# A change to a kernel

A Trainium2 kernel in Tile. Each change is traced through the code before it is run; then its result is given, and at the end why.

## The inputs

From the reference program:

~~~python
kernel_name = 'mk_gnn_preln_d1_gnn_r8_e1dc40'
_drawn_inputs = setup_inputs
def setup_inputs(seed: int=0):
    np.random.seed(seed)
    _w = jnp.asarray
    def _rec_inputs():
        import jax
        import jax.numpy as jnp
        _gk = jax.random.key(seed)
        x = -0.000202 + 1 * jax.random.normal(jax.random.fold_in(_gk, 1), (12500, 128), jnp.float32)
        src = jax.random.randint(jax.random.fold_in(_gk, 2), (200000,), 0, 12500, jnp.int32)
        dst = jax.random.randint(jax.random.fold_in(_gk, 3), (200000,), 0, 12500, jnp.int32)
        _o = jnp.argsort(dst, stable=True)
        src = src[_o]
        dst = dst[_o]
        edge_attr_128 = -8.16379e-05 + 0.999858 * jax.random.normal(jax.random.fold_in(_gk, 12), (200000, 128), jnp.float32)
        edge_weight = jax.random.uniform(jax.random.fold_in(_gk, 13), (200000,), jnp.float32, 0.0, 0.999998)
        return (x, src, dst, edge_attr_128, edge_weight)
    x, src, dst, edge_attr_128, edge_weight = _rec_inputs()
    def _L0_gnn_setup():
        import jax, jax.numpy as jnp
        import numpy as np
        N_NODES = 6250
        N_EDGES = 100000
        D = 128
        EPS = 1e-12
        key = jax.random.key(seed)
        ks = jax.random.split(key, 12)
        s = 1.0 / np.sqrt(D)
        return {'node_features': jax.random.normal(ks[0], (N_NODES, D), jnp.float32), 'edge_features': jax.random.normal(ks[1], (N_EDGES, D), jnp.float32), 'src': jax.random.randint(ks[2], (N_EDGES,), 0, N_NODES, jnp.int32), 'dst': jax.random.randint(ks[3], (N_EDGES,), 0, N_NODES, jnp.int32), 'edge_weight_raw': jax.random.uniform(ks[4], (N_EDGES,), jnp.float32), 'W_pool': jax.random.normal(ks[5], (D, D), jnp.float32) * s, 'b_pool': jnp.zeros((D,), jnp.float32), 'W1_self': jax.random.normal(ks[6], (D, D), jnp.float32) * s, 'W1_neigh': jax.random.normal(ks[7], (D, D), jnp.float32) * s, 'b1': jnp.zeros((D,), jnp.float32), 'W2_self': jax.random.normal(ks[8], (D, D), jnp.float32) * s, 'W2_neigh': jax.random.normal(ks[9], (D, D), jnp.float32) * s, 'b2': jnp.zeros((D,), jnp.float32)}
    _L0_gnn_all = _L0_gnn_setup()
    _L0_gnn_in = {k: v for k, v in _L0_gnn_all.items() if k in ('W_pool', 'b_pool', 'W1_self', 'W1_neigh', 'b1', 'W2_self', 'W2_neigh', 'b2')}
    del _L0_gnn_all
    return {'x': x, 'src': src, 'dst': dst, 'edge_attr_128': edge_attr_128, 'edge_weight': edge_weight, 'L0_gnn_W_pool': _L0_gnn_in['W_pool'], 'L0_gnn_b_pool': _L0_gnn_in['b_pool'], 'L0_gnn_W1_self': _L0_gnn_in['W1_self'], 'L0_gnn_W1_neigh': _L0_gnn_in['W1_neigh'], 'L0_gnn_b1': _L0_gnn_in['b1'], 'L0_gnn_W2_self': _L0_gnn_in['W2_self'], 'L0_gnn_W2_neigh': _L0_gnn_in['W2_neigh'], 'L0_gnn_b2': _L0_gnn_in['b2']}
def setup_inputs(seed=0):
    import zlib
    import numpy as np
    out = dict(_drawn_inputs(seed))
    spreads = {'L0_gnn_b_pool': (0.0, 0.8), 'L0_gnn_b1': (0.0, 0.8), 'L0_gnn_b2': (0.0, 0.1)}
    factors = {'edge_weight': 8.0, 'L0_gnn_W_pool': 8.0, 'L0_gnn_W1_neigh': 8.0, 'L0_gnn_W2_neigh': 8.0}
    for name, (base, spread) in spreads.items():
        noise = np.random.default_rng([zlib.crc32(name.encode()), seed]).standard_normal(out[name].shape)
        drawn = base * np.exp(spread * noise) if base else spread * noise
        out[name] = jnp.asarray(drawn.astype(out[name].dtype))
    for name, factor in factors.items():
        out[name] = (out[name] * factor).astype(out[name].dtype)
    return out
~~~

## The kernel

This version passes the check below. Parts that the changes do not touch are left out, as marked.

~~~python
from contextlib import ExitStack
import concourse.bass as bass
import concourse.tile as tile
from concourse import mybir
from concourse._compat import with_exitstack
F32 = mybir.dt.float32
BF16 = mybir.dt.bfloat16
I16 = mybir.dt.int16
I32 = mybir.dt.int32
U8 = mybir.dt.uint8
AF = mybir.ActivationFunctionType
OP = mybir.AluOpType
AX = mybir.AxisListType
PSUM = bass.MemoryType.PSUM
DRAM = bass.MemoryType.DRAM
P = 128
D = 128
G = 512
Q = 4
LW = 48
LAG = 4
NEG = -3.0e38
LN_EPS = 1e-5
TINY = 1e-12
PAST = 1 << 20
SLOW_B = 64
BL = 8
XC = 8
FIRST = 17
RING = 8
LATE = 4
EARLY = 3
WIDE = 18
LESS = 3 * WIDE
MID = 14
LEAST = LESS + 4 * MID
TABLES_AT = (8320, 58688)
BURST = 16
HIGH = 1.0e30
KEPT = 4
PAIR = 2
PART = 24
PART_AT = (0, 1, 9, 17)
ADDED = PART_AT[-1] + PART
SCRATCH = 8192
MORE = 3
REST = 256
LONG_REST = 320
@with_exitstack
def gnn_kernel(ctx, tc, x, src, dst, ew, w_pool, b_pool, w1s, w1n, b1, w2s, w2n, b2, out):
    nc = tc.nc
    N = x.shape[0]
    E = src.shape[0]
    HI = -(-N // P)
    NP = HI * P
    NF = N // P
    GF, TAIL = divmod(E, G)
    NG = GF + 1
    NT = -(-NG // P)
    RHO = N * G / E
    assert GF > LESS and NT == 4 and TAIL > 0 and TAIL % Q == 0 and E % SLOW_B == 0 and D == x.shape[1]
    const = ctx.enter_context(tc.tile_pool(name="const", bufs=1))
    dram = ctx.enter_context(tc.tile_pool(name="dram", bufs=1, space=DRAM))
    feat_d = dram.tile([NP, D], F32, name="feat_d")
    h_d = dram.tile([NP, D], F32, name="h_d")
    keep_d = dram.tile([NT * P, G], BF16, name="keep_d")
    s_d = dram.tile([2, NP], F32, name="s_d")
    at_d = dram.tile([2 * NT * P, G], I32, name="at_d")
    one_way, other_way = (const.tile([P, NP + LW], F32, name=f"way_{i}") for i in range(2))
# ... lines 70 to 72 left out
    srcT = const.tile([P, NT, Q, P], I32)
    ewT = const.tile([P, NT, Q, P], F32)
    w2T = const.tile([P, NT, Q, P], F32)
    locT = const.tile([P, NT, Q, P], BF16)
    lastT = const.tile([P, NT, Q // 2, P], F32)
    invT = const.tile([P, NT, Q // 2, P], F32)
    bases = const.tile([1, NT * P], I32)
    unfit = const.tile([1, 1], I32)
    W = {name: const.tile([P, D], F32, name=f"w_{name}") for name in ("pool", "1s", "1n", "2s", "2n")}
    b1_all, b2_all = (const.tile([P, D], F32, name=f"b_{i}") for i in range(2))
    spare = const.tile([P, LONG_REST], F32)
    bp_all = spare[:, :D]
    near_ones = const.tile([P, 3 * P], F32)
    ident = near_ones[:, P:2 * P]
    cols = const.tile([P, 2, LW], F32)
    both = ExitStack()
    rp = both.enter_context(tc.tile_pool(name="rows", bufs=1))
    gp = both.enter_context(tc.tile_pool(name="eg", bufs=1))
    prep = ExitStack()
    wk = prep.enter_context(tc.tile_pool(name="n0", bufs=2))
    ps = prep.enter_context(tc.tile_pool(name="n0p", bufs=2, space=PSUM))
    prep.enter_context(tc.manual_schedule())
    def node_groups():
        for t0 in range(0, HI, Q):
            yield t0, min(Q, HI - t0)
    def rows_of(a, t0, n):
        whole = min(n, NF - t0)
        if whole > 0:
            yield slice(0, whole), P, a[t0 * P:(t0 + whole) * P, :].rearrange("(q p) d -> p q d", p=P)
        if whole < n:
            yield slice(n - 1, n), N - NF * P, a[NF * P:N, :][:, None, :]
    full = [gp.tile([P, Q, D], F32, name=f"gt{k}") for k in range(RING + MORE)]
# ... lines 105 to 110 left out
    mid = ring[:RING] + ring[RING + 2:RING + 4] + ring[-NT:]
    assert len(ring) == WIDE and len(mid) == MID and FIRST < WIDE
    def buffer(g, wide):
        if not wide:
            return full[g % len(full)]
        if WIDE <= g < WIDE + 3:
            k = g - WIDE
            return (work(f"f{k}").rearrange("p (q d) -> p q d", d=D) if k < 2 else ewT[:, 1])
        h = g if g < WIDE else g - 3
        if h < LESS:
            return ring[h % WIDE]
        return mid[(h - LESS) % MID] if h < LEAST else full[(h - LEAST) % len(full)]
    dr = rp.tile([P, NT, G + 2], I32)
    er = rp.tile([P, NT, G], F32)
# ... lines 125 to 146 left out
    def runs(a, t0, n, q):
        return a[t0 * P:(t0 + n) * P, :].rearrange("(b p q) d -> p b (q d)", p=P, q=q)
    def in_runs(a, q):
        return a.rearrange("p (b q) d -> p b (q d)", q=q)
    def strided(a, t, n):
        t0 = t - t % n
        return a[:, t0 * P:(t0 + n) * P].rearrange("d (p q) -> d q p", q=n)[:, t % n, :]
    def load_x(t0, n):
        n = min(n, HI - t0)
        k = min(n, NF // Q * Q - t0)
        if k > 0:
            nc.sync.dma_start(in_runs(xs[:, t0:t0 + k, :], Q), runs(x, t0, k, Q))
            t0, n = t0 + k, n - k
        if n:
            for q, p, view in rows_of(x, t0, n):
                nc.sync.dma_start(xs[:p, t0 + q.start:t0 + q.stop, :], view)
# ... lines 163 to 171 left out
    bp_col = rp.tile([P, 1], F32)
    nc.sync.dma_start(bp_col, b_pool[:, None])
    b1_col, b2_col = (rp.tile([P, 1], F32, name=f"b{i}_col") for i in (1, 2))
    ones_w = rp.tile([P, P], F32)
    listed = rp.tile([P, P], I32)
# ... lines 177 to 193 left out
    diff = wk.tile([P, 3 * P], F32, bufs=1)
    nc.gpsimd.iota(diff, pattern=[[1, 3 * P]], base=-P, channel_multiplier=-1,
                   allow_small_or_imprecise_dtypes=True)
    nc.gpsimd.iota(cols[:, 0, :], pattern=[[1, LW]], base=0, channel_multiplier=0,
                   allow_small_or_imprecise_dtypes=True)
    nc.gpsimd.iota(cols[:, 1, :], pattern=[[1, LW]], base=1, channel_multiplier=0,
                   allow_small_or_imprecise_dtypes=True)
    need = rp.tile([P, NT], F32)
    nc.gpsimd.iota(need, pattern=[[P, NT]], base=-LAG, channel_multiplier=1,
                   allow_small_or_imprecise_dtypes=True)
    nc.gpsimd.memset(agg1[:, NP:], 0.0)
    nc.vector.tensor_scalar(near_ones, diff, 0.0, None, op0=OP.is_equal)
    shift = {name: near_ones[:, P - at:2 * P - at]
             for name, at in (("up", 1), ("up_wrap", 1 - P), ("down", -1), ("down_wrap", P - 1))}
    nc.vector.tensor_scalar(need, need, RHO, None, op0=OP.mult)
    late_nodes = rp.tile([P, LATE], F32)
    nc.gpsimd.iota(late_nodes, pattern=[[P, LATE]], base=(HI - LATE) * P, channel_multiplier=1,
                   allow_small_or_imprecise_dtypes=True)
    sums = rp.tile([P, NT + 2], F32)
    counts = rp.tile([P, NT + 2], F32)
    heads = rp.tile([P, NT + 2], F32)
    bad = rp.tile([P, NT, 8], F32)
    for tl in (sums, counts, heads):
        nc.vector.memset(tl, 0.0)
    ones_r = rp.tile([P, G], BF16)
    nc.vector.memset(ones_r, 1.0)
    def work(name, n=G, dtype=F32):
        return rp.tile([P, n], dtype, name=f"r_{name}")
    def columns(get, f, n):
        pt = get()
        for j in range(n):
            nc.tensor.transpose(pt[:, j, :], f[:, j * P:(j + 1) * P], ident)
        return pt[:, :n, :]
    def carried(get, a, t, near, wrap, step):
        pe = get()[:, 0, 0:1]
        nc.tensor.matmul(pe, shift[near], a[:, t + 1:t + 2], start=True, stop=False)
        nc.tensor.matmul(pe, shift[wrap], a[:, t + 1 + step:t + 2 + step], start=False, stop=True)
        return pe
    def backwards(a):
        return bass.AP(tensor=a.tensor, offset=a.offset + G - 1, ap=[list(a.ap[0]), [-1, G]])
    def pairs(a):
        return a.rearrange("p (c two) -> p c two", two=2)
    def beside(get, f):
        pt = get().rearrange("p q n -> p (q n)")
        nc.scalar.activation(pt, f, AF.Copy)
        return pt
    def at_pairs(out, f, op):
        nc.vector.tensor_reduce(out, pairs(f), axis=AX.X, op=op)
    def edges1(get, t):
        before, cur, behind = (dr[:, t, i:i + G] for i in range(3))
        begin = work("first", 1)
        nc.vector.tensor_copy(begin, cur[:, 0:1])
        less = work("real", 1)
        nc.vector.tensor_scalar(less, begin, 1.0, None, op0=OP.subtract)
        pn = beside(get, cur)
        yield
        goes = work("goes", dtype=BF16)
        nc.vector.tensor_tensor(goes, pn, before, OP.is_equal)
        keep = work("keep", dtype=BF16)
        nc.vector.tensor_scalar(keep, goes, 1.0, -NEG, op0=OP.subtract, op1=OP.mult)
# ... lines 254 to 261 left out
        pe = get()[0:1, 0, :]
        nc.tensor.matmul(pe, begin, ident, start=True, stop=True)
        yield
        nc.vector.tensor_copy(bases[0:1, t * P:(t + 1) * P], pe)
# ... lines 266 to 275 left out
        yield
        first = work("first", 1)
        nc.vector.tensor_copy(first, pe)
        yield
        pw = beside(get, er[:, t, :])
        yield
        nc.vector.tensor_tensor_scan(pw, goes, pw, first, op0=OP.mult, op1=OP.add)
        yield
        nc.vector.tensor_tensor(er[:, t, :], pw, last, OP.mult)
# ... lines 285 to 301 left out
    def edges2(get, t):
        before, cur, behind = (dr[:, t, i:i + G] for i in range(3))
        begin = work("first", 1)
        nc.vector.tensor_copy(begin, cur[:, 0:1])
        pn = beside(get, cur)
        yield
        goes = work("goes", dtype=BF16)
        nc.vector.tensor_tensor(goes, pn, before, OP.is_equal)
        yield
        last = work("last", dtype=BF16)
        nc.vector.tensor_tensor(last, pn, behind, OP.not_equal)
        yield
        loc = work("f1")
        nc.vector.tensor_scalar(loc, pn, begin, None, op0=OP.subtract)
        yield
        pt = columns(get, loc, Q)
# ... lines 318 to 326 left out
        yield
        first = work("first", 1)
        nc.vector.tensor_copy(first, pe)
        yield
        pc = beside(get, ones_r)
        yield
        nc.vector.tensor_tensor_scan(pc, goes, pc, first, op0=OP.mult, op1=OP.add)
        yield
        fw = work("f0")
# ... lines 336 to 342 left out
    def edges3(get, t):
# ... lines 344 to 346 left out
        stays = work("goes", dtype=BF16)
        nc.vector.tensor_tensor(stays, pn, behind, OP.is_equal)
        yield
        pw = beside(get, er[:, t, :])
# ... lines 351 to 356 left out
        yield
        first = work("first", 1)
        nc.vector.tensor_copy(first, pe)
        yield
        pw = beside(get, er[:, t, :])
        yield
        bw = work("f0")
        nc.vector.tensor_tensor_scan(backwards(bw), backwards(stays), backwards(pw), first,
                                     op0=OP.mult, op1=OP.add)
        yield
# ... lines 367 to 369 left out
    def fitness(get, t):
        before, cur, behind = (dr[:, t, i:i + G] for i in range(3))
        begin = work("first", 1)
        nc.vector.tensor_copy(begin, cur[:, 0:1])
        pn = beside(get, cur)
        yield
# ... lines 376 to 380 left out
        loc = work("f1")
        nc.vector.tensor_scalar(loc, pn, float(N - 1), begin, op0=OP.min, op1=OP.subtract)
        last = work("last", dtype=BF16)
        yield
# ... lines 385 to 392 left out
        for j, at in enumerate(PART_AT):
            c = slice(j * P, (j + 1) * P)
            nc.vector.tensor_scalar(wrong[:, c], pn[:, c], begin, float(at), op0=OP.subtract, op1=OP.is_lt)
        yield
        early = work("early", 1)
        nc.vector.tensor_reduce(early, wrong, axis=AX.X, op=OP.max)
        yield
        one = work("one", 1)
        nc.vector.tensor_tensor(one, before[:, 0:1], behind[:, G - 1:G], OP.is_equal)
        real = work("real", 1)
        nc.vector.tensor_scalar(real, begin, float(PAST), None, op0=OP.is_lt)
        nc.vector.tensor_tensor(bad[:, t, 2:3], one, real, OP.mult)
        nc.vector.tensor_tensor(bad[:, t, 7:8], early, real, OP.mult)
        nc.vector.tensor_tensor(bad[:, t, 3:4], begin, need[:, t:t + 1], OP.is_lt)
        yield
        after = work("after", 1)
        nc.vector.tensor_scalar(after, behind[:, G - 1:G], float(N), begin, op0=OP.min, op1=OP.subtract)
        nc.vector.tensor_scalar(bad[:, t, 5:6], after, float(LW), None, op0=OP.is_gt)
        nc.vector.tensor_tensor(after, begin, before[:, 0:1], OP.subtract)
        nc.vector.tensor_scalar(bad[:, t, 6:7], after, float(LW), None, op0=OP.is_gt)
        yield
        at_pairs(loc[:, :G // 2], last, OP.min)
        yield
        nc.vector.tensor_reduce(bad[:, t, 4:5], loc[:, :G // 2], axis=AX.X, op=OP.max)
    def verdict(get):
        all_bad = work("first", 1)
        nc.vector.tensor_reduce(all_bad, bad, axis=AX.XY, op=OP.max)
        pu = get()[0:1, 0, 0:1]
        nc.tensor.matmul(pu, all_bad, ones_f, start=True, stop=True)
        yield
        nc.vector.tensor_copy(unfit, pu)
    ones_f = rp.tile([P, 1], F32)
    nc.vector.memset(ones_f, 1.0)
    eps = rp.tile([P, 1], F32)
    nc.vector.memset(eps, LN_EPS)
    def pq():
        return ps.tile([P, Q, P], F32, name="pq")
    def sources():
        for t in range(NT):
            f = wk.tile([P, G], F32, name="sf")
# ... lines 433 to 436 left out
            for layer in range(2):
                row = (layer * NT + t) * P
                place = wk.tile([P, G], I32, name="sa")
# ... lines 440 to 443 left out
    def edges_of(g):
        ne = G if g < GF else TAIL
        return *divmod(g, P), ne, [(j, min(P, ne - j * P)) for j in range(-(-ne // P))]
    def gather(gt, table_d, g, only=None, last=None, besides=()):
        t, r, ne, chunks = edges_of(g)
        limit = {} if last is None else dict(bounds_check=last, oob_is_err=False)
        for j, k in chunks if only is None else chunks[only:only + 1]:
            if any(c.j == j and c.takes(g) for c in besides):
                continue
            nc.gpsimd.indirect_dma_start(
                out=gt[:k, j, :], out_offset=None, in_=table_d[:, :],
                in_offset=bass.IndirectOffsetOnAxis(ap=srcT[:k, t, j, r:r + 1], axis=0), **limit)
            if table_d is not x:
                nc.gpsimd.memset(spare[:, :REST], 0.0)
            elif g > 0:
                nc.gpsimd.memset(spare, 0.0)
        return gt
    gts = {}
    raws = {}
    def raw_stats(r):
        mv = rp.tile([P, Q, 2], F32, name="raw_mv", bufs=3)
        for q in range(Q):
            st = rp.tile([P, 6], F32, name="raw_st", bufs=2)
            nc.vector.bn_stats(st, gts[r][:, q, :])
            nc.vector.bn_aggr(mv[:, q, :], st)
        rstd = rp.tile([P, Q], F32, name="raw_rstd", bufs=3)
        nc.scalar.activation(rstd, mv[:, :, 1], AF.Sqrt, bias=eps)
        raws[r] = mv, rstd
    def raw_scale(r):
        mv, rstd = raws[r]
        nc.vector.reciprocal(rstd, rstd)
        off = rp.tile([P, Q], F32, name="raw_off", bufs=3)
        nc.vector.scalar_tensor_tensor(off, mv[:, :, 0], -1.0, rstd, op0=OP.mult, op1=OP.mult)
        raws[r] = off, rstd
    def raw_norm(r):
        off, rstd = raws.pop(r)
        for q in range(Q):
            nc.scalar.activation(gts[r][:, q, :], gts[r][:, q, :], AF.Relu, bias=off[:, q:q + 1],
                                 scale=rstd[:, q:q + 1])
    def raw_columns(get, r):
        pt = raws[r] = get()
        for q in range(Q):
            nc.tensor.transpose(pt[:, q, :], gts[r][:, q, :], ident)
    def raw_back(r):
        nc.scalar.activation(gts[r], raws.pop(r), AF.Copy)
    def raw_product(get, r):
        pf = raws[r] = get()
        nc.tensor.matmul(pf.rearrange("p q n -> p (q n)"), W["pool"],
                         gts[r].rearrange("p q n -> p (q n)"), start=True, stop=True)
    ends = rp.tile([P, 4], F32)
    signs, zero_high = ends[:, 0:1], ends[:, 2:4]
    def sign_tiles(part):
        for k, v in enumerate((-1.0, 1.0)):
            nc.vector.memset(pairs(part)[:, :, k], v)
        for k, v in enumerate((0.0, HIGH)):
            nc.vector.memset(zero_high[:, k:k + 1], v)
        nc.vector.tensor_tensor(part, ident, part, OP.mult)
        nc.vector.tensor_reduce(signs, part, axis=AX.X, op=OP.add)
    first_edges = edges1(pq, 0)
    source_steps = sources()
    rest = load_rest()
    groups = list(node_groups())
    offs, rstds, pts, pfs = ({} for _ in range(4))
    raw_chunks = [(r, j) for r in range(FIRST) for j in range(Q)]
    def split_bias():
        hi, mid = (wk.tile([P, D], BF16, name=f"b_{k}", bufs=1) for k in ("hi", "mid"))
        low, acc = (wk.tile([P, D], F32, name=f"b_{k}", bufs=1) for k in ("low", "acc"))
        nc.vector.tensor_copy(hi, bp_all)
        nc.vector.tensor_tensor(low, bp_all, hi, OP.subtract)
        nc.vector.tensor_copy(mid, low)
        nc.vector.tensor_tensor(low, low, mid, OP.subtract)
        nc.vector.tensor_scalar(acc, hi, ident[:, 0:1], None, op0=OP.mult)
        for k, part in ((1, mid), (2, low)):
            nc.vector.scalar_tensor_tensor(acc, part, ident[:, k:k + 1], acc, op0=OP.mult, op1=OP.add)
        rows = wk.tile([P, Q, D], BF16, name="b_rows", bufs=1)
        nc.vector.tensor_copy(rows, acc[:, None, :].to_broadcast([P, Q, D]))
        return rows
    ws, kts = {}, {}
    def weight_rows(g, w):
        n = edges_of(g)[2]
        ws[g] = w
        nc.sync.dma_start(w[:, :n], ew[None, g * G:g * G + n].to_broadcast([P, n]))
    def keep_rows(g, kt):
        n = min(kt.shape[1], NG - g)
        rows = keep_d[g:g + n, :]
        nc.sync.dma_start(kt[:, :n, :], bass.AP(tensor=rows.tensor, offset=rows.offset,
                                                ap=[[0, P], [G, n], [1, G]]))
        for k in range(n):
            kts[g + k] = kt[:, k, :]
    def clip(g, on_scalar):
        t0, n = groups[g]
        pf = pfs.pop(g)
        fr = wk.tile([P, Q, D], F32, name="fr", bufs=3)
        if on_scalar:
            nc.scalar.activation(fr[:, :n, :], pf[:, :n, :], AF.Relu)
        else:
            nc.vector.tensor_scalar(fr[:, :n, :], pf[:, :n, :], 0.0, None, op0=OP.max)
        nc.sync.dma_start(runs(feat_d, t0, n, n), in_runs(fr[:, :n, :], n))
    for i in range(len(groups) + 3):
        at = [groups[i - k] if 0 <= i - k < len(groups) else None for k in range(3)]
        if at[1]:
            t0, n = at[1]
            rstd = rstds.pop(i - 1)
            nc.vector.reciprocal(rstd, rstd)
            off = wk.tile([P, Q], F32, name="off")
            nc.vector.tensor_tensor(off, offs.pop(i - 1), rstd, OP.mult)
            xn = wk.tile([P, Q, D], F32, name="xn")
            pt = pts[i - 1] = ps.tile([P, Q, P], F32, name="pt")
# ... lines 552 to 555 left out
            if 1 < i < 9:
                nc.gpsimd.memset(xs[:, t0, 0:1], 0.0)
        if 0 <= i - 4 < len(groups) - 2:
            clip(i - 4, i % 4 == 3)
        if at[0]:
            t0, n = at[0]
            mv = wk.tile([P, Q, 2], F32, name="mv")
            if n < Q:
                nc.vector.memset(mv, 1.0)
            for q in range(n):
                st = wk.tile([P, 6], F32, name="st")
                nc.vector.bn_stats(st, xs[:, t0 + q, :])
                nc.vector.bn_aggr(mv[:, q, :], st)
            rstd = rstds[i] = wk.tile([P, Q], F32, name="rstd")
            nc.scalar.activation(rstd, mv[:, :, 1], AF.Sqrt, bias=eps)
            offs[i] = ps.tile([P, Q], F32, name="neg")
            nc.vector.tensor_scalar(offs[i], mv[:, :, 0], -1.0, None, op0=OP.mult)
        if at[2]:
            t0, n = at[2]
            rows = one_way[:, t0 * P:(t0 + n) * P].rearrange("d (p q) -> d q p", q=n)
            nc.scalar.activation(rows if n == Q else h0T[:, t0:t0 + n, :], pts.pop(i - 2)[:, :n, :], AF.Copy)
            pf = pfs[i - 2] = ps.tile([P, Q, D], F32, name="pf")
            nc.tensor.matmul(pf[:, :n, :], ones_r[0:3, :P], bias_rows[0:3, :n, :], start=True, stop=False)
# ... lines 579 to 588 left out
        if i == 3:
            sign_tiles(wk.tile([P, P], F32, name="signed", bufs=1))
# ... lines 591 to 594 left out
        while raw_chunks and 1 <= i <= 17:
            r, j = raw_chunks[0]
            if r >= WIDE - NT and i < 15 or r > WIDE - 3 and i < 17 or i < 9 and len(raw_chunks) <= Q * FIRST - 3 * i:
                break
            gts[r] = gather(buffer(r, True), x, r, only=j)
            raw_chunks.pop(0)
        if i == len(groups) - 1:
            w_first, kt_first = (rp.tile([P, G], F32, name=f"r_f{k}") for k in range(2))
# ... lines 603 to 615 left out
            raw_norm(1)
        if 0 <= k < 3:
            raw_stats(k)
    for steps in (first_edges, rest, source_steps):
        for _ in steps:
            pass
    prep.close()
    def background():
        for t in range(1, NT):
            yield P * t - 2 * KEPT, edges1, t
        for t in range(NT):
            yield NG, edges2, t
        for t in reversed(range(NT)):
            yield NG, edges3, t
        for t in range(NT):
            yield NG, fitness, t
        yield NG, lambda get, t: verdict(get), 0
    class Columns:
        def __init__(self, engine, copy, ahead_of, table, layer, lists, slot, after, lead, j, every, first, end,
                     even=False, within=8):
            self.engine, self.copy, self.ahead_of = engine, copy, ahead_of
            self.table, self.layer, self.at = table.bitcast(U8), layer, TABLES_AT[layer]
            self.lists, self.slot, self.j = lists, slot, j
            self.place, self.held, self.plan = {}, {}, {}
            self.order, self.ready, self.pending = [], set(), None
            while (g := first + int(len(self.place) * every)) < end:
                part = len(self.place) * every % 1 if even else 0
                self.place[g] = len(self.place) % 2
                span = min(every, within)
                begin = g - int(span) - lead
                steps = P // BURST
                assert begin >= 3
                for turn, step in ((begin - 2, self.load), *((g + k, step) for k, step in after)):
                    self.plan.setdefault(turn, []).append((step, g, 0))
                for k in range(steps):
                    turn = begin + int(k * span / steps + part)
                    self.plan.setdefault(turn, []).append((self.fetch, g, k * BURST))
                    self.order.append((g, k * BURST, turn))
        def takes(self, g):
            return g in self.place
        def column(self, at):
            at = at.with_bounds(min_val=self.at, max_val=self.at + 4 * (N - 1), guaranteed_mod_val=0, out_of_modulus=4)
            return self.table[:, bass.ds(at - self.at, 4)].bitcast(F32)
        def load(self, g, _):
            row = self.layer * NT * P + g
            nc.sync.dma_start(self.lists[self.place[g]], at_d[row:row + 1, self.j * P:(self.j + 1) * P])
            self.ready.add(g)
        def places_of(self, g, r):
            _, self.held[g, r] = nc.values_load_multi_w_load_instructions(
                self.lists[self.place[g]][:, r:r + BURST], [self.engine], min_val=self.at,
                max_val=self.at + 4 * (N - 1),
                skip_runtime_bounds_check_because="sources of edges are nodes, as the gathers have it")
        def fetch(self, g, r):
            if (g, r) not in self.held:
                self.places_of(g, r)
            self.copy(self.slot(g), r, [self.column(at) for at in self.held.pop((g, r))])
            now = next(k for k, o in enumerate(self.order) if o[:2] == (g, r))
            for g2, r2, turn in self.order[now + 1:now + 2]:
                if g2 in self.ready:
                    self.pending = g2, r2
                    if self.ahead_of is not None and (not self.ahead_of or turn == self.order[now][2]):
                        self.ahead()
        def ahead(self):
            if self.pending:
                self.places_of(*self.pending)
                self.pending = None
        def fetch_one(self, i):
            left = self.plan.get(i, [])
            for n, (step, g, r) in enumerate(left):
                if step == self.fetch:
                    del left[n]
                    step(g, r)
                    break
        def turn(self, i, *steps):
            for step, g, r in self.plan.get(i, ()):
                if step in steps:
                    step(g, r)
    def lists_of(k):
        return [listed[at:at + 1, :] for at in (64 * k, 64 * k + 32)]
    def by_scalar(out, in_, **scale):
        nc.scalar.activation(out, in_, AF.Copy, **scale)
    def one_by_one(slot, r, columns_read):
        for e, column in enumerate(columns_read, r):
            by_scalar(slot[:, e:e + 1], column)
    def two_by_two(slot, r, columns_read):
        for e in range(0, BURST, 2):
            nc.vector.scalar_tensor_tensor(slot[:, r + e:r + e + 2], zero_high, columns_read[e],
                                           columns_read[e + 1].to_broadcast([P, 2]),
                                           op0=OP.subtract, op1=OP.min)
    def pairs_of(g):
        t, r, ne, _ = edges_of(g)
        return t, r, ne, [(j, min(P, ne // 2 - j * P)) for j in range(-(-ne // (2 * P)))]
    def wide1(t):
        return Q if t < (HI - LATE) // Q * Q else PAIR if t < HI - LATE else 1
    def wide2(t):
        return Q if t < NF // Q * Q else 1
    def turns(wide, behind, least=0):
        out = {}
        g = i = 0
        for n in range(HI):
            while g < NG - 1 and (g + 1 - LAG) * RHO < (n - n % wide(n) + wide(n)) * P:
                g += 1
            i = max(i + 1, g + behind, least)
            out[i] = n
        return out
    held = {}
    def first_of(g):
        return max(0, int((g - LAG) * RHO) - 1)
    def window_at(engine, g):
        if g % BL == 0 or engine not in held:
            lo = g // BL * BL
            _, held[engine] = nc.values_load_multi_w_load_instructions(
                bases[0:1, lo:min(lo + BL, NG)], [engine], min_val=0, max_val=N - 1,
                skip_runtime_bounds_check_because="destinations of edges are nodes, as the gathers have it")
        return held[engine][g % BL]
    own = {}
    def linear(ps, t, n, nT, self_w, neigh_w, bias=None):
        po = own.pop(t, None)
        if po is None:
            po = ps.tile([P, D], F32, name="pn")
            linear_own(po, t, self_w, n)
        if bias is not None:
            nc.tensor.matmul(po, ident, bias, start=False, stop=False)
        nc.tensor.matmul(po, nT, W[neigh_w], start=False, stop=True)
        return po
    def linear_own(po, t, self_w, n=1):
        nc.tensor.matmul(po, strided(turned_to[self_w], t, n), W[self_w], start=True, stop=False)
    together = {}
    def nodes1(wk, ps, t, nT, store=True):
        n = wide1(t) if store else 1
        po = linear(ps, t, n, nT, "1s", "1n")
        yield
        r = wk.tile([P, D], F32, name="r", bufs=2)
        nc.vector.tensor_tensor(r, po, b1_all, OP.add)
        yield
        sq = wk.tile([P, D], F32, name="sq", bufs=1)
        ss = wk.tile([P, 1], F32)
# ... lines 753 to 759 left out
        else:
            if t % n == 0:
                together["h"] = wk.tile([P, n, D], F32, name=f"h{n}", bufs=2)
# ... lines 763 to 770 left out
        ph = ps.tile([P, P], F32, name="pn")
# ... lines 772 to 774 left out
    def flat(a):
        return a.rearrange("p q n -> p (q n)")
    def linear_quad(pn, t, agg, self_w, neigh_w):
        c = slice(t * P, (t + Q) * P)
        po = flat(pn())
        nc.tensor.matmul(po, W[self_w], turned_to[self_w][:, c], start=True, stop=False)
        nc.tensor.matmul(po, W[neigh_w], agg[:, c], start=False, stop=True)
        return po
    def quad1(wk, pn, t):
        po = linear_quad(pn, t, agg1, "1s", "1n")
        yield
        sq = wk.tile([P, G], F32, name="sq4", bufs=1)
        hT = wk.tile([P, G], F32, name="hT4", bufs=1)
# ... lines 788 to 804 left out
        h = wk.tile([P, G], F32, name="sq4", bufs=1).rearrange("p (q d) -> p q d", d=D)
        nc.scalar.activation(h, ph, AF.Copy)
        nc.sync.dma_start(runs(h_d, t, Q, Q), in_runs(h, Q))
    def quad2(wk, pn, t, xr):
        po = linear_quad(pn, t, agg2, "2s", "2n")
        yield
        oT = wk.tile([P, G], F32, name="oT4", bufs=1)
# ... lines 812 to 817 left out
        o = wk.tile([P, Q, D], F32, name="o4", bufs=2)
        nc.vector.tensor_tensor(o, pt, xr, OP.add)
        nc.sync.dma_start(runs(out, t, Q, Q), in_runs(o, Q))
    def x_rows(wk, t, n, bufs):
        xr = wk.tile([P, n, D], F32, name=f"xr{n}", bufs=bufs)
        if n > 1:
            nc.sync.dma_start(in_runs(xr, n), runs(x, t, n, n))
        else:
            (q, p, view), = rows_of(x, t, 1)
            nc.sync.dma_start(xr[:p], view)
        return xr
    def nodes2(wk, ps, t, n, nT, xr):
        po = linear(ps, t, n, nT, "2s", "2n", b2_all)
        yield
        (q, p, view), = rows_of(out, t, 1)
        if t % n == 0:
            together["o"] = wk.tile([P, n, D], F32, name=f"o{n}", bufs=2)
        all_o = together["o"]
        o, xr = all_o[:p, t % n, :], xr[:p, t % n, :]
        nc.vector.scalar_tensor_tensor(o, po[:p, :], 0.0, xr, op0=OP.max, op1=OP.add)
        if n == 1:
            nc.sync.dma_start(view, all_o[:p])
        elif t % n == n - 1:
            nc.sync.dma_start(runs(out, t + 1 - n, n, n), in_runs(all_o, n))
    def stages(steps):
        for _ in steps:
            pass
    with tc.manual_schedule(), tc.tile_pool(name="ew", bufs=3) as wk, \
            tc.tile_pool(name="ep", bufs=3, space=PSUM) as ps:
        jobs = [(due, job(lambda: ps.tile([P, Q, P], F32, name="pq", bufs=1), t)) for due, job, t in background()]
        def side_step():
            while jobs:
                due, steps = jobs[0]
                if next(steps, jobs) is jobs:
                    jobs.pop(0)
                elif i < due:
                    break
        pms, scs, sels, prs, rws, pas = ({} for _ in range(6))
        bycol = []
        for k, engine, copy, j, every, first in ((0, mybir.EngineType.DVE, two_by_two, 1, 6.5, FIRST + 14),):
            def slot(g, j=j):
                return buffer(g, True)[:, j, :]
            def multiplied(g, _, j=j, slot=slot):
                nc.tensor.matmul(pms[g][:, j * P:(j + 1) * P], W["pool"], slot(g), start=True, stop=True)
            def cut(g, _, k=k, j=j):
                part = pms[g][:, j * P:(j + 1) * P]
                for sign, some in ((1.0, part),) if k else ((-1.0, pairs(part)[:, :, 0]), (1.0, pairs(part)[:, :, 1])):
                    nc.scalar.activation(some, some, AF.Relu, bias=bp_col, scale=sign)
            bycol.append(Columns(engine, copy, k == 0, one_way, 0, lists_of(k), slot,
                                 ((0, multiplied), (0, cut)), 1, j, every, first, NG - 1))
            bycol[-1].multiplied, bycol[-1].cut = multiplied, cut
        two_pr = ps.tile([P, 2, Q // 2, D], F32, bufs=1)
        turn = turns(wide1, 6)
        busy = {}
        def keep_tile():
            return wk.tile([P, KEPT, G], BF16, name="kt", bufs=2)
        def begin_node():
            if i in turn:
                n = turn[i]
                if wide1(n) < Q:
                    st = nodes1(wk, ps, n, strided(agg1, n, wide1(n)))
                    next(st)
                    busy[i + 1, 1] = st
                elif n % Q == 0:
                    st = quad1(wk, pn, n)
                    next(st)
                    for k, at in ((1, 1), (2, 2), (3, 1), (4, 3), (5, 6), (6, 7)):
                        busy[i + k, -at] = st
        def due(k):
            return i - k if 0 <= i - k < NG else None
        def window_copy(g):
            if g is not None:
                at = window_at(mybir.EngineType.Activation, g).with_bounds(
                    min_val=first_of(g), max_val=N - 1, guaranteed_mod_val=0, out_of_modulus=1)
                nc.scalar.activation(agg1[:, bass.ds(at, LW)], pas.pop(g), AF.Copy)
        def node_stage(k):
            if (i, k) in busy:
                st = busy.pop((i, k))
                next(st, None)
                if 0 < k < 5:
                    busy[i + 1, k + 1] = st
            if k > 0:
                node_stage(-k)
        def pq():
            return ps.tile([P, Q, P], F32, name="pq", bufs=1)
        def pn():
            return ps.tile([P, Q, P], F32, name="pn")
        keep_rows(2, keep_tile())
        carry = NEG
        for i in range(max(turn) + 6):
# ... lines 908 to 915 left out
            if i % KEPT == 0 and i and i + 2 < NG:
                keep_rows(i + 2, keep_tile())
            if FIRST <= i < NG:
                gts[i] = gather(buffer(i, True), feat_d, i, besides=bycol)
            if i + 1 < NG:
                weight_rows(i + 1, wk.tile([P, G], F32, name="gs", bufs=2))
            if i < NG:
                pms[i] = ps.tile([P, G], F32, name="pm", bufs=3)
            if i < FIRST:
                if i > 0:
                    nc.scalar.activation(pms[i], raws.pop(i).rearrange("p q n -> p (q n)"), AF.Relu, bias=bp_col)
                if i + 1 < FIRST:
                    raw_columns(pn, i + 1)
                if i + 2 < FIRST:
                    raw_scale(i + 2)
                    raw_norm(i + 2)
                if i + 1 < FIRST:
                    raw_back(i + 1)
            elif i < NG:
                gt = gts.pop(i)
                for c in bycol:
                    c.turn(i, c.multiplied, c.cut)
                for j, k in reversed(edges_of(i)[3]):
                    if any(c.j == j and c.takes(i) for c in bycol):
# ... lines 940 to 944 left out
            if g is not None:
                t, r, ne, chunks = pairs_of(g)
                rws[g] = wk.tile([P, Q // 2, D], F32, name="rows", bufs=2)
                pr = prs.pop(g)
                for j, k in (((slice(0, Q // 2), P),) if ne == G else chunks):
                    nc.scalar.activation(rws[g][:k, j, :], pr[:k, j, :], AF.Copy)
            g = due(1)
# ... lines 952 to 957 left out
            if due(3) is not None:
                t, r, _, chunks = pairs_of(due(3))
                sel = sels[due(3)] = wk.tile([P, Q // 2, LW], F32, name="sel", bufs=2)
                picks = [(sel[:k, j, :], k, t, j, r) for j, k in chunks]
            def pick():
                if picks:
                    part, k, t, j, r = picks.pop(0)
                    nc.vector.tensor_scalar(part, cols[:k, 1, :], lastT[:k, t, j, r:r + 1],
                                            invT[:k, t, j, r:r + 1], op0=OP.is_equal, op1=OP.mult)
            for c in bycol[:1]:
                c.ahead()
            pick()
            if g is not None:
                carry = pm[:, ne - 1:ne]
                sc = scs[g] = wk.tile([P, G // 2], F32, name="sc", bufs=2)
# ... lines 973 to 978 left out
            if i < NG:
                n = edges_of(i)[2]
                rows = pms[i] if i else gts[i].rearrange("p q n -> p (q n)")
                nc.vector.tensor_tensor(pms[i][:, :n], rows[:, :n], ws.pop(i)[:, :n], OP.mult)
                gts.pop(i, None)
# ... lines 984 to 998 left out
            if g is not None:
                chunks = pairs_of(g)[3]
                pas[g] = ps.tile([P, D], F32, name="pn")[:, :LW]
                rows, sel = rws.pop(g), sels.pop(g)
                for j, k in chunks:
                    nc.tensor.matmul(pas[g], rows[:k, j, :], sel[:k, j, :], start=j == 0,
                                     stop=j == len(chunks) - 1)
            if i >= NG - 2:
                begin_node()
            n = HI - 2 + i - NG
            if n in (HI - 2, HI - 1) and turn.get(i + 5) == n:
                own[n] = ps.tile([P, G], F32, name="pm", bufs=3)[:, :D]
                linear_own(own[n], n, "1s")
            node_stage(2)
            if i + 1 < FIRST:
                raw_product(pq, i + 1)
            if i + 3 < FIRST:
                raw_stats(i + 3)
            if i >= FIRST and i % 3:
                side_step()
            for c in bycol:
                c.turn(i, c.load, c.fetch)
        assert not busy
        i = NG
        side_step()
        for e in range(EARLY):
            gather(early[e], h_d[:(HI - LATE) * P], e, last=(HI - LATE) * P - 1)
    with tc.manual_schedule(), tc.tile_pool(name="ew2", bufs=3) as wk, \
            tc.tile_pool(name="ep2", bufs=2, space=PSUM) as ps:
        place = ps.tile([P, 2, Q, PART], F32, bufs=1)
        hit, iota = place[:, 0], place[:, 1]
        flip = ps.tile([P, 2, P], F32, bufs=1)
        for j, at in enumerate(PART_AT):
            nc.vector.tensor_copy(iota[:, j, :], cols[:, 0, at:at + PART])
        bycol = []
        for k, engine, copy, j, every, first in ((0, mybir.EngineType.DVE, two_by_two, 1, 2.75, 12),):
            def slot(g, j=j):
                return buffer(g, False)[:, j, :]
            def turned(g, _, k=k, slot=slot):
                nc.tensor.transpose(flip[:, k], slot(g), ident)
            def back(g, _, k=k, slot=slot):
                by_scalar(slot(g), flip[:, k], **({} if k else {"scale": signs}))
            bycol.append(Columns(engine, copy, False if k else None, other_way, 1, lists_of(k), slot,
                                 ((-2, turned), (0, back)), 4, j, every, first, NG - 5, True, 5))
            bycol[-1].turned, bycol[-1].back = turned, back
        nc.vector.memset(agg2, 0.0)
        ss, pas, xrs = ({} for _ in range(3))
        def places(g):
            t, r, _, _ = edges_of(g)
            nc.vector.tensor_tensor(hit, iota, locT[:, t, :, r:r + 1].to_broadcast([P, Q, PART]), OP.is_equal)
        def weighted(g):
            t, r, _, _ = edges_of(g)
            ss[g] = wk.tile([P, Q, PART], F32, name="s")
            nc.vector.tensor_tensor(ss[g], hit, w2T[:, t, :, r:r + 1].to_broadcast([P, Q, PART]), OP.mult)
        def window_product(g):
            chunks = edges_of(g)[3]
            pas[g] = ps.tile([P, ADDED], F32, name="pa", bufs=3)
            gt, s = gts.pop(g), ss.pop(g)
            for j, k in reversed(chunks):
                nc.tensor.matmul(pas[g][:, PART_AT[j]:PART_AT[j] + PART], gt[:k, j, :], s[:k, j, :],
                                 start=j == len(chunks) - 1, stop=j == 0, skip_group_check=True)
        def window_add(g, at):
            n = ADDED if g < GF else PART_AT[len(edges_of(g)[3]) - 1] + PART
            nc.vector.tensor_tensor(agg2[:, bass.ds(at, n)], pas.pop(g)[:, :n], agg2[:, bass.ds(at, n)], OP.add)
        sbs = []
        for e in range(EARLY):
            sbs.append(wk.tile([P, G], I32, name=f"sb{e}", bufs=1))
            nc.sync.dma_start(sbs[e], src[None, e * G:(e + 1) * G].to_broadcast([P, G]))
        def early_groups():
            for e in range(EARLY):
                one = dr.bitcast(F32)[:, :LATE, :G]
                for k in range(LATE):
                    nc.vector.tensor_scalar(one[:, k, :], sbs[e], late_nodes[:, k:k + 1], None, op0=OP.is_equal)
                    if k % 2:
                        yield
                pl = ps.tile([P, Q, D], F32, name="pl", bufs=1)
# ... lines 1075 to 1086 left out
                _, at = nc.values_load_multi_w_load_instructions(
                    bases[0:1, e:e + 1], [mybir.EngineType.DVE], min_val=0, max_val=N - 1,
                    skip_runtime_bounds_check_because="destinations of edges are nodes, as the gathers have it")
                window_add(e, at[0])
                yield
        turn = turns(wide2, 3, 2 * EARLY * (Q + 6))
        late, quads = None, {}
        def pn():
            return ps.tile([P, Q, P], F32, name="pn")
        def quad_stage(k):
            if (i, k) in quads:
                next(quads.pop((i, k)), None)
        first_groups = early_groups()
        for i in range(max(turn) + 2):
            for c in bycol:
                c.turn(i, c.load)
            if EARLY <= i < NG:
                gts[i] = gather(buffer(i, False), h_d, i, besides=bycol)
# ... lines 1105 to 1108 left out
            if EARLY <= i < NG:
                weighted(i)
            if i + 4 in turn:
                n = turn[i + 4]
                if n % wide2(n) == 0:
                    xr = x_rows(wk, n, wide2(n), 2)
# ... lines 1115 to 1120 left out
            for c in bycol[:1]:
                c.ahead()
                c.fetch_one(i)
            if i in turn:
                n, xr = turn[i], xrs.pop(turn[i])
                if wide2(n) < Q:
                    late = nodes2(wk, ps, n, 1, strided(agg2, n, 1), xr)
# ... lines 1128 to 1139 left out
            if i == NG - 1:
                for n in (HI - 2, HI - 1):
                    own[n] = flip[:, 0] if n % 2 else ps.tile([P, Q, D], F32, name="pl", bufs=1)[:, 0]
                    linear_own(own[n], n, "2s")
            g = i - 2
            if EARLY <= g < NG:
                window_add(g, window_at(mybir.EngineType.DVE, g))
            for c in bycol[:1]:
                c.ahead()
            for c in bycol:
                c.turn(i, c.back)
            for c in bycol:
                c.turn(i, c.turned)
            for c in bycol[1:]:
                c.fetch_one(i)
            for c in bycol:
                c.turn(i, c.fetch)
        assert late is None and not quads
    both.close()
    def each_edge(wk, body):
        with tc.For_i(0, E, SLOW_B) as e0:
            si = wk.tile([1, SLOW_B], I32)
            di = wk.tile([1, SLOW_B], I32)
            wb = wk.tile([P, SLOW_B], F32)
            nc.sync.dma_start(si, src[None, bass.ds(e0, SLOW_B)])
            nc.sync.dma_start(di, dst[None, bass.ds(e0, SLOW_B)])
            nc.sync.dma_start(wb, ew[None, bass.ds(e0, SLOW_B)].to_broadcast([P, SLOW_B]))
            for i in range(SLOW_B):
                s = nc.vector.value_load(si[0:1, i:i + 1], min_val=0, max_val=N - 1)
                d = nc.vector.value_load(di[0:1, i:i + 1], min_val=0, max_val=N - 1)
                body(bass.ds(s, 1), bass.ds(d, 1), wb[:, i:i + 1])
    flag = nc.values_load(unfit[0:1, 0:1], min_val=0, max_val=P)
    with tc.If(flag > 0):
        with tc.tile_pool(name="gt", bufs=1) as tp, tc.tile_pool(name="gw", bufs=2) as wk, \
                tc.tile_pool(name="gp", bufs=2, space=PSUM) as ps:
# ... lines 1175 to 1177 left out
            def count(s, d, w):
                nc.vector.tensor_tensor(acc[:, d], acc[:, d], w, OP.add)
                nc.vector.tensor_scalar(flat[:, d], flat[:, d], 1.0, None, op0=OP.add)
            each_edge(wk, count)
            for t0, n in node_groups():
                c = slice(t0 * P, (t0 + n) * P)
                k = n * P
                s1 = wk.tile([P, Q * P], F32)
                nc.vector.tensor_scalar(s1[:, :k], acc[:, c], TINY, None, op0=OP.max)
                nc.vector.reciprocal(s1[:, :k], s1[:, :k])
                s2 = wk.tile([P, Q * P], F32)
# ... lines 1189 to 1195 left out
            tab = tp.tile([P, NP], F32)
            bp_col = tp.tile([P, 1], F32)
            nc.sync.dma_start(bp_col, b_pool[:, None])
            for t in range(HI):
                (q, p, view), = rows_of(x, t, 1)
                xr = wk.tile([P, D], F32, name="gx")
                nc.vector.memset(xr, 0.0)
                nc.sync.dma_start(xr[:p, :], view[:, 0, :])
                st = wk.tile([P, 6], F32)
                mv = wk.tile([P, 2], F32)
# ... lines 1206 to 1211 left out
                pt = ps.tile([P, P], F32)
                nc.tensor.transpose(pt, xr, ident)
                nc.scalar.activation(h0T[:, t, :], pt, AF.Relu)
            for t0, n in node_groups():
                pf = ps.tile([P, Q * P], F32)
# ... lines 1217 to 1220 left out
            def scaled(i, t, acc):
                sb = wk.tile([P, P], F32)
                nc.sync.dma_start(sb, s_d[i:i + 1, t * P:(t + 1) * P].to_broadcast([P, P]))
                nT = wk.tile([P, P], F32)
                nc.vector.tensor_tensor(nT, acc[:, t * P:(t + 1) * P], sb, OP.mult)
                return nT
            def largest(s, d, w):
                nc.vector.scalar_tensor_tensor(acc[:, d], tab[:, s], w, acc[:, d],
                                               op0=OP.mult, op1=OP.max)
# ... lines 1230 to 1234 left out
            def add(s, d, w):
                nc.vector.scalar_tensor_tensor(sums2[:, d], table2[:, s], w, sums2[:, d],
                                               op0=OP.mult, op1=OP.add)
# ... lines 1238 to 1240 left out
_INS = ["x", "src", "dst", "edge_weight", "L0_gnn_W_pool", "L0_gnn_b_pool", "L0_gnn_W1_self",
        "L0_gnn_W1_neigh", "L0_gnn_b1", "L0_gnn_W2_self", "L0_gnn_W2_neigh", "L0_gnn_b2"]
def build(inputs):
# ... lines 1244 to 1248 left out
    for name in _INS:
        a = np.ascontiguousarray(inputs[name])
        arrays[f"in_{name}"] = a
        args.append(nc.dram_tensor(f"in_{name}", a.shape, mybir.dt.from_np(a.dtype),
                                   kind="ExternalInput").ap())
    args.append(nc.dram_tensor("out", inputs["x"].shape, F32, kind="ExternalOutput").ap())
# ... lines 1255 to 1257 left out
def kernel(**inputs):
    from concourse.bass_utils import run_bass_kernel_spmd
    nc, arrays = build(inputs)
    return run_bass_kernel_spmd(nc, [arrays], core_ids=[0]).results[0]["out"]
~~~

## The check

Each version is built for the chip and then run in the instruction-level simulator with its race detector on. The run must end, and the outputs must be finite and agree with the reference within bounds. A version can fail by a data race, a semaphore race, a deadlock, NaN or inf, wrong values, a read of memory that it has not written, or a refusal by the build. The simulator fills memory that was never written with NaN and refuses most reads of bytes that still belong to an earlier tile. Tile gives a tile its slot at its first write; tiles of one tag take their slots in the order in which the code first writes them, while other ready work may be reordered; a deadlock over slots is found when the kernel is built.

## Change 1, to the kernel above

~~~diff
--- before.py
+++ after.py
@@ -491,6 +491,7 @@
         nc.tensor.matmul(pf.rearrange("p q n -> p (q n)"), W["pool"],
                          gts[r].rearrange("p q n -> p (q n)"), start=True, stop=True)
     ends = rp.tile([P, 4], F32)
+    nc.gpsimd.tensor_scalar(ends, cols[:, 0, :4], ends[:, 0:1], ends[:, 1:2], op0=OP.is_equal, op1=OP.mult)
     signs, zero_high = ends[:, 0:1], ends[:, 2:4]
     def sign_tiles(part):
         for k, v in enumerate((-1.0, 1.0)):
~~~

### Trace

1. The diff has one hunk with one added line, after `ends = rp.tile([P, 4], F32)`: `nc.gpsimd.tensor_scalar(ends, cols[:, 0, :4], ends[:, 0:1], ends[:, 1:2], op0=OP.is_equal, op1=OP.mult)`. It writes all four columns of `ends` (SBUF, pool `rows`, bufs=1, 16 bytes per partition). It reads `cols[:, 0, 0:4]` and two pointer scalars, `ends[:, 0:1]` and `ends[:, 1:2]`. No tile, tag, PSUM bank or shape is added.

2. Who writes `cols[:, 0, :4]` before this line? `nc.gpsimd.iota(cols[:, 0, :], pattern=[[1, LW]], base=0, channel_multiplier=0, ...)` stands earlier in the code and fills 48 columns on 128 partitions. The stream operand is therefore written, with values 0, 1, 2, 3. Each Q7 core serves the same 16 partitions in both instructions, so the cross-core stale read that the Trainium skill describes for consecutive Pool instructions does not arise here. This operand is sound.

3. Who writes `ends[:, 0:1]` and `ends[:, 1:2]` before the new line? The name `ends` is created on the line directly above, by a `tile()` call that writes nothing. The views `signs, zero_high = ends[:, 0:1], ends[:, 2:4]` come after. The writers are inside `sign_tiles`: `nc.vector.memset(zero_high[:, k:k + 1], v)` fills columns 2 and 3, and `nc.vector.tensor_reduce(signs, part, axis=AX.X, op=OP.add)` fills column 0. Column 1 has no printed writer at all besides the new line.

4. When does `sign_tiles` run? The call is `if i == 3: sign_tiles(wk.tile([P, P], F32, name="signed", bufs=1))` inside the `for i in range(len(groups) + 3)` loop, which is traced after the definition. In program order the new instruction is thus the first access to `ends`, and a dependency tracker orders the later writes after it, never before. Could left-out lines between the tile and the new instruction write it? The diff context shows the two lines adjacent, so none exist. Could an earlier line write the same bytes under another name? The tile is its own slot in a bufs=1 pool with its own tag; nothing printed aliases it, and `ends` is not defined before that line. The scalars are read unwritten.

5. Does the build object first? Tile gives a tile its slot at its first write. The new instruction both reads and writes `ends`, so its slot is obtained at this very instruction, with the reads of columns 0 and 1 falling on bytes that no instruction has written. Whether the builder refuses a tile read before any write is not stated by the printed code. The check lists a read of memory that it has not written as its own failure, and the simulator fills such memory with NaN.

6. Is the instruction otherwise legal? All operands are in SBUF, fp32, starting at partition 0; no PSUM operand is touched by GpSimd. Output is [P, 4] and input is [P, 4]; both scalars are [P, 1] fp32. The Trainium skill does not say that GpSimd refuses a `tensor_scalar` with pointer scalars; it describes elementwise work there as merely slower. The overlap of output with scalars raises a second question: column 0 is overwritten while it is a scalar source, yet the values are already undefined, so this adds nothing ahead of the first fault.

7. Would the value matter if the read were let through? `is_equal` of 0..3 against NaN gives 0, and 0 times NaN is NaN, so `ends` would hold NaN in all columns. At i == 3 columns 0, 2 and 3 are overwritten by `sign_tiles`. The readers are `two_by_two` (`zero_high`) in both edge sweeps and `back` (`"scale": signs`) in the second sweep. Both run after that i == 3 write. Column 1 has no printed reader. So the outputs would probably be unharmed, and wrong values do not follow; the only exposure is the read itself, or the NaN it makes on the way.

8. Neighbours on GpSimd: before it, in printed lines, stand the iotas and `agg1` memset; after it come the indirect gathers from i == 1 on. The added write must precede the vector writes at i == 3, an ordinary write-after-write edge that Tile tracks, even under `manual_schedule`. No cycle appears, since the instruction waits on nothing later: its inputs are the iota result and unwritten bytes. Neither a race nor a deadlock follows.

9. Weighing: the certain fault is the read of `ends[:, 0:1]` and `ends[:, 1:2]` before any writer, on every schedule, at the instruction itself. The NaN produced there is the secondary consequence, met after the read. A refusal at build for the same cause is possible but no printed line supports it. The forecast is a failure by reading memory never written.

Verdict before the run: it reads memory that it has not written, or goes out of bounds (chance of passing: 4 in 100).

### Result

The version read memory that it had not written, or went out of bounds.

~~~text
RuntimeError: Attempt to read data for sbuf tensor ends_170 (id: 54) accessed memory that's uninitialized
~~~

## Trying a fix

Steps 3 and 5 found it: `ends_170` (id 54) is the SBUF tile `ends`, and the uninitialized bytes are the pointer scalars `ends[:, 0:1]` and `ends[:, 1:2]` of the added line. A repair must write both columns first.

~~~diff
--- before.py
+++ after.py
@@ -492,4 +492,5 @@
                          gts[r].rearrange("p q n -> p (q n)"), start=True, stop=True)
     ends = rp.tile([P, 4], F32)
+    nc.vector.memset(ends[:, 0:2], 0.0)
     nc.gpsimd.tensor_scalar(ends, cols[:, 0, :4], ends[:, 0:1], ends[:, 1:2], op0=OP.is_equal, op1=OP.mult)
     signs, zero_high = ends[:, 0:1], ends[:, 2:4]
~~~

The memset writes both scalar columns on all 128 partitions, and Tile makes the GpSimd read wait for it. With zero scalars every result is zero, so the overlap of output and scalars cannot change a value. `sign_tiles` later overwrites columns 0, 2 and 3 before their readers. No tile or byte is added. The remaining risk is a refusal of the overlapping operands that the first message hid, or an unsuspected ordering wait; both seem unlikely. Chance of passing: 91 in 100.

The patched version passed the check.

The run confirms that the written columns end the uninitialized read, and it raised no objection to the overlap of output and scalars; the patched version was not run on a chip. The patch cures the fault and keeps the added instruction whole. It gives up only a little freedom: GpSimd now waits for the VectorE memset. What the instruction computes is all zeros, and no printed reader uses them.

## Why change 1 failed

The deciding rule is the stated check: what a `tensor_scalar` reads, pointer scalars included, needs an earlier write of the same bytes, and an instruction's own output does not count as that write. Before the change, the first printed accesses to `ends` were the writes in `sign_tiles` at `i == 3`, ahead of its readers.

On a chip the scalars would be whatever bytes lay there. Columns 0, 2 and 3 are rewritten at `i == 3` before the printed readers `two_by_two` and `back` use them, and column 1 has no printed reader. By the printed code only the checker objects; not run on a chip.

The trace in hindsight. Steps 3 and 4 decided it, and they hold. The result settles the doubt left in step 5: the builder did not refuse the kernel, and the simulator stopped at the read. Step 7's outcome for the outputs was not run, because the run ended earlier; it rests on the printed readers only. In the patched version the NaN of step 7 cannot arise from the scalars, which are zero.

To carry over. When a change adds an instruction that reads a tile, look for an earlier write of the bytes that each of its inputs reads, pointer scalars included, and do not count the instruction's own output as that write.
